# A change to a kernel

A Trainium2 kernel in raw Bass for eight cores. Each change is traced through the code before it is run; then its result is given, and at the end why.

## The inputs

From the reference program:

~~~python
kernel_name = 'mk_prb_d1_jaxref_1024_48b3e3'
def setup_inputs(seed: int = 0):
    np.random.seed(seed)
    _w = jnp.asarray
    def _L0_attn_setup():
        import jax, jax.numpy as jnp
        import numpy as np
        B, L, D, N = (2, 2048, 1024, 16)
        H = D // N
        THETA = 10000.0
        def apply_rope(x):
            l, h = (x.shape[-2], x.shape[-1])
            freqs = THETA ** (-jnp.arange(0, h, 2, dtype=jnp.float32) / h)
            ang = jnp.arange(l, dtype=jnp.float32)[:, None] * freqs
            cos, sin = (jnp.cos(ang), jnp.sin(ang))
            x_even = x[..., 0::2]
            x_odd = x[..., 1::2]
            out_even = cos * x_even - sin * x_odd
            out_odd = sin * x_even + cos * x_odd
            return jnp.stack((out_even, out_odd), axis=-1).reshape(x.shape)
        key = jax.random.key(seed)
        ks = jax.random.split(key, 9)
        s = 0.02
        return {'x': jax.random.normal(ks[0], (B, L, D), dtype=jnp.float32), 'Wq': jax.random.normal(ks[1], (D, D), dtype=jnp.float32) * s, 'bq': jax.random.normal(ks[2], (D,), dtype=jnp.float32) * s, 'Wk': jax.random.normal(ks[3], (D, D), dtype=jnp.float32) * s, 'bk': jax.random.normal(ks[4], (D,), dtype=jnp.float32) * s, 'Wv': jax.random.normal(ks[5], (D, D), dtype=jnp.float32) * s, 'bv': jax.random.normal(ks[6], (D,), dtype=jnp.float32) * s, 'Wo': jax.random.normal(ks[7], (D, D), dtype=jnp.float32) * s, 'bo': jax.random.normal(ks[8], (D,), dtype=jnp.float32) * s, 'scale': jnp.ones((1,), dtype=jnp.float32) * H ** (-0.5)}
    _L0_attn_in = _L0_attn_setup()
    def _L0_ffn_setup():
        import jax, jax.numpy as jnp
        import numpy as np
        THRESHOLD = 0.1
        key = jax.random.key(seed)
        k1, k2, k3 = jax.random.split(key, 3)
        B, S, D, E = (4, 4096, 1024, 8)
        inputs = jax.random.normal(k1, (B, S, D), dtype=jnp.float32)
        gate_w = jax.random.normal(k2, (D, E), dtype=jnp.float32) * 0.02
        gate_b = jnp.zeros((E,), dtype=jnp.float32)
        expert_w = jax.random.normal(k3, (E, D, D), dtype=jnp.float32) * 0.02
        expert_b = jnp.zeros((E, D), dtype=jnp.float32)
        return {'inputs': inputs, 'gate_w': gate_w, 'gate_b': gate_b, 'expert_w': expert_w, 'expert_b': expert_b}
    _L0_ffn_in = _L0_ffn_setup()
    _d = {
        "L0_attn_x": _L0_attn_in["x"],
        "L0_attn_Wq": _L0_attn_in["Wq"],
        "L0_attn_bq": _L0_attn_in["bq"],
        "L0_attn_Wk": _L0_attn_in["Wk"],
        "L0_attn_bk": _L0_attn_in["bk"],
        "L0_attn_Wv": _L0_attn_in["Wv"],
        "L0_attn_bv": _L0_attn_in["bv"],
        "L0_attn_Wo": _L0_attn_in["Wo"],
        "L0_attn_bo": _L0_attn_in["bo"],
        "L0_attn_scale": _L0_attn_in["scale"],
        "L0_ffn_gate_w": _L0_ffn_in["gate_w"],
        "L0_ffn_gate_b": _L0_ffn_in["gate_b"],
        "L0_ffn_expert_w": _L0_ffn_in["expert_w"],
        "L0_ffn_expert_b": _L0_ffn_in["expert_b"],
    }
    _x0 = _d["L0_attn_x"]
    _d["L0_attn_x"] = jax.random.normal(jax.random.fold_in(jax.random.key(seed), 1), (16, 2048, 1024), dtype=_x0.dtype)
    del _x0
    return _d
~~~

## The kernel

This version passes the check below. Parts that the changes do not touch are left out, as marked.

~~~python
import numpy as np
from contextlib import ExitStack
import concourse.bass as bass
import concourse.mybir as mybir
from concourse.bass_utils import run_bass_kernel_spmd
F32 = mybir.dt.float32
BF16 = mybir.dt.bfloat16
AF = mybir.ActivationFunctionType
ALU = mybir.AluOpType
AX = mybir.AxisListType
BC = 2
L = 2048
DM = 1024
NH = 16
HD = 64
NP = 8
NWIN = 4
NT = 16
NFC = 8
NQ = 4
NSLOT = 160
NBETWEEN = 10
LAG_V = 1
NFIRST = 4
LAG_T = 2
LAG_W = 9
WIN0 = (0, 2, 6, 12)
def moment_slot(m):
    return m // 20 if m % 20 == 16 else None
def slot_list():
    return [(dc, win, ds) for dc in range(NP) for win in range(NWIN) for ds in range(2 * win + 2)]
def tail_steps(s):
    out = [("moe", p // 8, p % 8, tt) for p in range(NBETWEEN, 15) for tt in range(NT)]
    lag = LAG_W if s == 0 else NT
    for k in range(NT + lag):
        if k < NT:
            out.append(("moe", 1, 7, k))
        if s == 0 and 0 <= k - LAG_T < NT:
            out.append(("ln", 0, 0, k - LAG_T))
        if k == 5 and s == 0:
            out.append(("bv", 1, 0, 0))
        if 0 <= k - lag < NT:
            out.append(("wo", 1, 8, k - lag))
    if s == 0:
        for tt in range(NT):
            out.append(("v0", 0, 0, tt))
        out.append(("bv", 0, 0, 0))
    for tt in range(NT):
        out.append(("wo", 0, 8, tt))
    return out
def group_numbers():
    num = {}
    for s in range(BC):
        for p in range(NBETWEEN):
            for tt in range(NT):
                num[(s, p // 8, p % 8, tt)] = len(num)
        for kind, icol, e, tt in tail_steps(s):
            if kind in ("moe", "wo"):
                num[(s, icol, e, tt)] = len(num)
    return num
def build_program():
    nc = bass.Bass("TRN2", target_bir_lowering=False, detect_race_conditions=False,
                   dynamic_dma_scratch_size=8192)
    def din(name, shape):
        return nc.dram_tensor(name, list(shape), F32, kind="ExternalInput").ap()
    x_d = din("x", (BC, L, DM))
    wqk_d = din("wqk", (4, 128, 4096))
    wv_d = din("wv", (2, 128, NFC * 512))
    wex_d = din("wex", (9, 2, 128, NFC * 512))
    gw_d = din("gw", (128, 64))
    bqk_d = din("bqk", (128, 16))
    bvz_d = din("bvz", (128, NFC * 9))
    ebx_d = din("ebx", (128, DM))
    gb_d = din("gb", (128, 128))
    ct_d = din("ct", (128, L))
    st_d = din("stb", (128, L))
    tri_d = din("tri", (128, 256))
    idn_d = din("idn", (128, 128))
    e32_d = din("e32", (128, 32))
    eye_d = din("eye", (32, 4))
    scl_d = din("scl", (128, 1))
    out_d = nc.dram_tensor("out", [BC, L, DM], F32, kind="ExternalOutput").ap()
    part_d = nc.dram_tensor("part", [BC, L, 512], F32, kind="Internal").ap()
    rec_d = nc.dram_tensor("rec", [BC * NP, 2 * L], BF16, kind="Internal").ap()
    es = ExitStack()
    def sb(name, shape, dt):
        return es.enter_context(nc.sbuf_tensor("s_" + name, list(shape), dt))
    def sem(name):
        return es.enter_context(nc.semaphore(name))
    xnT = sb("xnT", (128, NFC * L), BF16)
    qo = sb("qo", (128, NP * L), BF16)
    kT = sb("kT", (128, NP * L), BF16)
    kTf = kT[:, :].bitcast(F32)
    qof = qo[:, :].bitcast(F32)
    vh = sb("vh", (128, NT * DM), BF16)
    vhf = vh[:, :].bitcast(F32)
    R1 = sb("R1", (128, 8192), F32)
    Ct = R1[:, 0:2048]
    St = R1[:, 2048:4096]
    tc = [R1[:, 4096 + i * 512: 4608 + i * 512] for i in range(4)]
    wvf = R1[:, 4096:8192]
    stg = R1[:, 6144:8192].bitcast(BF16)
    W = [sb("w0", (128, 4096), BF16), sb("w1", (128, 4096), BF16)]
    Z = sb("Z", (128, 8192), BF16)
    SM = Z[:, 6144:8192].bitcast(F32)
    XS = sb("XS", (128, 2048), F32)
    sqb = XS[:, :].bitcast(BF16)
    rb = sqb[:, 2048:4096]
    XT = sb("XT", (128, 2048), BF16)
    XTf = XT[:, :].bitcast(F32)
    ta = [(tc[0], tc[1]), (XTf[:, 0:512], XTf[:, 512:1024])]
    lg = XTf[:, 0:128]
    ge = XTf[:, 128:256]
    gw1 = XTf[:, 256:384]
    idb = sb("idb", (128, 128), BF16)
    tri = sb("tri", (128, 256), BF16)
    gws = sb("gws", (128, 64), BF16)
    e32 = sb("e32", (128, 32), BF16)
    bvz = sb("bvz", (128, NFC * 9), BF16)
    ones = sb("ones", (32, 128), BF16)
    one32 = sb("one32", (128, 32), BF16)
    ebx = sb("ebx", (128, DM), BF16)
    aug = sb("aug", (128, L), BF16)
    bqk = sb("bqk", (128, 16), F32)
    gbt = sb("gbt", (128, 128), F32)
    eye = sb("eye", (32, 4), F32)
    scl = sb("scl", (128, 1), F32)
    st12 = sb("st12", (128, 24), F32)
    mvar = sb("mvar", (128, 2 * NT), F32)
    lr1 = sb("lr1", (128, NT), F32)
    lr2 = sb("lr2", (128, NT), F32)
    warm = sb("warm", (128, 1), F32)
    rstd = sb("rstd", (128, NT), F32)
    nmr = sb("nmr", (128, NT), F32)
    stat = sb("stat", (64, 16), F32)
    sthi = sb("sthi", (32, 16), F32)
    stm = sb("stm", (32, 8), F32)
    stp = sb("stp", (32, 4), F32)
    dg = sb("dg", (32, 16), BF16)
    negm = sb("negm", (128, 16), F32)
    g16 = sb("g16", (128, 16), F32)
    g16r = sb("g16r", (128, 16), F32)
    wcol = sb("wcol", (128, 128), F32)
    wbf = sb("wbf", (128, 128), BF16)
    RS = sb("RS", (128, 128), F32)
    RT = sb("RT", (128, 32), F32)
    RR = sb("RR", (128, 32), BF16)
    P = [es.enter_context(nc.psum_tensor("P%d" % i, [128, 512], F32)) for i in range(8)]
    OP, SP = P[6], P[7]
    AI = AF.Identity
    GN = group_numbers()
    SLOTS = slot_list()
    def pt(m, kp, h):
        o = ((m % 3) * 4 + kp * 2 + h) * 512
        return Z[:, o:o + 512]
    def x_tile(s, tt):
        if s == 0:
            src = kTf if tt < 8 else qof
            return src[:, (tt % 8) * 1024:(tt % 8 + 1) * 1024]
        if tt == 0:
            return XS[:, 0:1024]
        src = kTf if tt <= NP else vhf
        return src[:, (tt - 1) % NP * 1024:((tt - 1) % NP + 1) * 1024]
    def done_in(m):
        return range(m - 1, m + 1) if m % 2 else range(0)
    s_id = sem("id")
    s_gw = sem("gw_")
    s_cb = sem("cb")
    s_cf = sem("cf")
    s_ms = sem("ms")
    s_wf = [sem("wf%d" % i) for i in range(4)]
    s_wc = sem("wc")
    s_wv = [sem("wv0"), sem("wv1")]
    s_w = [sem("wl0"), sem("wl1")]
    s_cs = sem("cs")
    s_x = [sem("x%d" % i) for i in range(NT)]
    s_bn = sem("bn")
    s_ag = sem("ag")
    s_ep = sem("ep")
    s_va = sem("va")
    s_rs = sem("rs")
    s_nm = sem("nm")
    s_xn = sem("xn")
    s_tp = sem("tp")
    s_xt = sem("xt")
    s_vp = sem("vp")
    s_ve = sem("ve")
    s_gl = sem("gl")
    s_pe = sem("pe")
    s_po = sem("po")
    s_t1 = sem("t1")
    s_t2 = sem("t2")
    s_t3 = sem("t3")
    s_t4 = sem("t4")
    s_re = sem("re")
    s_ro = sem("ro")
    s_sq = sem("sq")
    s_mv = [sem("mv0"), sem("mv1")]
    s_sp = sem("sp_")
    s_sr = sem("sr")
    s_scl = sem("scl_")
    s_m1 = sem("m1")
    s_m2 = sem("m2")
    s_m3 = sem("m3")
    s_m4 = sem("m4")
    s_rt = sem("rt")
    s_dg = sem("dg_")
    s_nb = sem("nb")
    s_ng = sem("ng")
    s_g = sem("g_")
    s_gx = sem("gx")
    s_wb = sem("wb")
    s_wt = sem("wt")
    s_wa = sem("wa")
    s_sc = sem("sc")
    s_ex = sem("ex")
    s_mk = sem("mk")
    s_av = sem("av")
    s_ob = sem("ob")
    s_sm = sem("sm")
    s_sd = [sem("sd0"), sem("sd1")]
    s_ra = sem("ra")
    s_rr = sem("rr")
    s_rd = sem("rd")
    s_rb = sem("rb_")
    s_on = sem("on")
    s_mo = sem("mo")
    s_hf = sem("hf")
    s_ac = sem("ac")
    s_ax = [sem("ax%d" % i) for i in range(4)]
    s_ps = [sem("ps0"), sem("ps1")]
    s_pl = [sem("pl%d" % i) for i in range(4)]
    s_bz = sem("bz")
    s_eb = sem("eb")
    s_o1 = sem("o1")
    s_o0 = sem("o0")
    def half_no(s, t, qd, half):
        return ((s * 2 + t) * NQ + qd) * 2 + half
    def item_no(s, t, qd, win):
        return ((s * 2 + t) * NQ + qd) * NWIN + win
    def load_no(s, kind, icol, e):
        if kind == "qk":
            return s * 22 + e
        return s * 22 + (4 + icol * 8 + e if e < 8 else 21 - icol)
    def sent_to(w):
        n = w // 4
        return (n * 6 + (2, 0, 6, 0)[w % 4]) if w % 2 == 0 else n * 8 + (0, 4, 0, 8)[w % 4]
    def sum_rows(win):
        return ((0, 0), (0, 1)) if win == 0 else ((0, 0), (0, 1), (1, 0), (1, 1))
    def win_no(s, dc, win):
        return (s * NP + dc) * NWIN + win
    def tensor_program(t):
        def transposes(s, tt):
            n = s * NT + tt
            t.wait_ge(s_xn, n + 1)
            if n >= 2:
                t.wait_ge(s_xt, n - 1)
            bank = P[2 + tt % 2][:, :].bitcast(BF16)
            for fc in range(NFC):
                mm = t.transpose(bank[:, fc * 128:(fc + 1) * 128],
                                 XT[:, (tt % 2) * 1024 + fc * 128:(tt % 2) * 1024 + (fc + 1) * 128],
                                 idb[:, :])
            mm.then_inc(s_tp, 1)
        def v_group(s, half, tt):
            g = s * 32 + half * NT + tt
            if g >= 2:
                t.wait_ge(s_ve, g - 1)
            if tt == 0:
                if g > 0:
                    t.wait_ge(s_wv[half], 16 * (s + half))
                if half == 1:
                    t.wait_ge(s_ve, g)
            bank = P[4 + tt % 2]
            for fc in range(NFC):
                if g == 0:
                    t.wait_ge(s_wc, fc + 1)
                mm = t.matmul(bank[:, 0:512], xnT[:, fc * L + tt * 128: fc * L + (tt + 1) * 128],
                              Z[:, half * 4096 + fc * 512: half * 4096 + fc * 512 + 512],
                              start=(fc == 0), stop=(fc == NFC - 1))
            mm.then_inc(s_vp, 1)
        def gate(s, tt):
            if s > 0 and tt == 0:
                t.wait_ge(s_ob, win_no(s, 0, 0))
                t.wait_ge(s_sm, win_no(s, 0, 0))
            for fc in range(NFC):
                mm = t.matmul(P[7][:, tt * 8:(tt + 1) * 8],
                              xnT[:, fc * L + tt * 128: fc * L + (tt + 1) * 128],
                              gws[:, fc * 8:(fc + 1) * 8], start=(fc == 0), stop=(fc == NFC - 1))
            if tt == NT - 1:
                mm.then_inc(s_gl, 1)
        def stats(h):
            t.wait_ge(s_sq, h + 1)
            if h > 0:
                t.wait_ge(s_sr, h)
            o = (h % 2) * 2048
            for eo in range(2):
                for w2 in range(2):
                    mm = t.matmul(P[6][32 * w2:32 * w2 + 32, 0:512], e32[:, :],
                                  sqb[:, o + eo * 1024 + w2 * 512: o + eo * 1024 + w2 * 512 + 512],
                                  start=(eo == 0), stop=(eo == 1))
            mm.then_inc(s_sp, 1)
        def wait_weights(ld):
            t.wait_ge(s_w[ld % 2], 16 * (ld // 2 + 1))
        def group(s, icol, e, tt):
            g = GN[(s, icol, e, tt)]
            bank = P[g % 2]
            if tt == 0:
                wait_weights(load_no(s, "ex", icol, e))
            if g >= 2:
                t.wait_ge(s_ac, g - 1)
            wsl = W[load_no(s, "ex", icol, e) % 2]
            src = xnT if e < 8 else qo
            if e == 8:
                t.wait_ge(s_wa, 2 * (s + 1))
                t.wait_ge(s_eb, 2 - icol)
                t.matmul(bank[:, 0:512], aug[:, tt * 128:(tt + 1) * 128],
                         ebx[:, icol * 512:(icol + 1) * 512], start=True, stop=False)
                if icol == 1 and tt == 0:
                    t.wait_ge(s_on, NP * (s + 1))
            for fc in range(NFC):
                mm = t.matmul(bank[:, 0:512], src[:, fc * L + tt * 128: fc * L + (tt + 1) * 128],
                              wsl[:, fc * 512:(fc + 1) * 512],
                              start=(fc == 0 and e < 8), stop=(fc == NFC - 1))
                if fc == NFC - 1:
                    mm.then_inc(s_mo, 1)
                yield
        def two_groups(s, j):
            p, ta = 2 * j // NT, 2 * j % NT
            icol, e = p // 8, p % 8
            ld = load_no(s, "ex", icol, e)
            g = GN[(s, icol, e, ta)]
            if ta == 0:
                wait_weights(ld)
            if g >= 2:
                t.wait_ge(s_ac, g)
            def part(tt, fc, lo, start):
                return t.matmul(P[tt % 2][:, 0:512],
                                xnT[lo:lo + 64, fc * L + tt * 128: fc * L + (tt + 1) * 128],
                                W[ld % 2][lo:lo + 64, fc * 512:(fc + 1) * 512],
                                start=start and fc == 0, stop=not start and fc == NFC - 1)
            for fc in range(NFC):
                part(ta, fc, 0, True)
                mb = part(ta + 1, fc, 64, True)
                if fc == NFC - 1:
                    mb.then_inc(s_hf, 1)
                yield
            t.wait_ge(s_hf, s * NSLOT // 2 + j + 1)
            for fc in range(NFC):
                ma = part(ta, fc, 64, False)
                mb = part(ta + 1, fc, 0, False)
                if fc == NFC - 1:
                    ma.then_inc(s_mo, 1)
                    mb.then_inc(s_mo, 1)
                yield
        def scores(s, m, kp):
            dc, win, ds = SLOTS[m]
            mg = s * NSLOT + m
            kc = ds * 2 + kp
            off = max(0, (kc - 4 * win) * 128)
            if mg > 0:
                t.wait_ge(s_ex, 2 * (mg - 1) + kp + 1)
            for h in range(2):
                mm = t.matmul(P[2 + kp * 2 + h][:, off:512],
                              kT[h * 64:h * 64 + 64, dc * L + kc * 128: dc * L + (kc + 1) * 128],
                              qo[h * 64:h * 64 + 64, dc * L + win * 512 + off: dc * L + (win + 1) * 512],
                              start=True, stop=True)
            mm.then_inc(s_sc, 1)
        def values(s, m):
            dc, win, ds = SLOTS[m]
            mg = s * NSLOT + m
            if ds == 0 and win_no(s, dc, win) > 0:
                t.wait_ge(s_ob, win_no(s, dc, win))
                t.wait_ge(s_sm, win_no(s, dc, win))
            for kp in range(2):
                kc = ds * 2 + kp
                off = max(0, (kc - 4 * win) * 128)
                t.wait_ge(s_ex, 2 * mg + kp + 1)
                if kc >= 4 * win:
                    t.wait_ge(s_mk, win_no(s, dc, win) * 4 + kc - 4 * win + 1)
                vb = kc * DM + dc * 128
                for q in range(4):
                    t.matmul(OP[q * 32:q * 32 + 32, off:512], vh[:, vb + q * 32:vb + q * 32 + 32],
                             pt(m, kp, q // 2)[:, off:512], start=kc == 0, stop=kc == 4 * win + 3)
            for kp in range(2):
                kc = ds * 2 + kp
                off = max(0, (kc - 4 * win) * 128)
                for h in range(2):
                    r = h * 32 if win == 0 else kp * 64 + h * 32
                    mm = t.matmul(SP[r:r + 32, off:512], one32[:, :], pt(m, kp, h)[:, off:512],
                                  start=ds == 0 and (kp == 0 or win > 0),
                                  stop=ds == 2 * win + 1 and (kp == 1 or win > 0))
            last = ds == 2 * win + 1
            if last:
                mm.then_inc(s_av, 1)
        t.wait_ge(s_id, 16)
        for s in range(BC):
            if s == 0:
                for k in range(NT + LAG_V):
                    if k < NT:
                        transposes(0, k)
                    if k == LAG_V:
                        t.wait_ge(s_gw, 16)
                    if k >= LAG_V:
                        t.wait_ge(s_xt, k - LAG_V + 1)
                        v_group(0, 0, k - LAG_V)
                        gate(0, k - LAG_V)
                t.wait_ge(s_cb, 16 * 4)
                t.wait_ge(s_ms, 2)
            for tq in range(2):
                for qd in range(NQ):
                    ld = load_no(s, "qk", 0, tq * 2 + qd // 2)
                    if qd % 2 == 0:
                        wait_weights(ld)
                    for win in range(NWIN):
                        it = item_no(s, tq, qd, win)
                        b = (it % 2) * 2
                        if it >= 2:
                            t.wait_ge(s_t4, it - 1)
                        if s > 0 and tq == 0 and qd == 0:
                            t.wait_ge(s_ac, GN[(s - 1, 0, 8, NT - 1)] + 1)
                        for eo in range(2):
                            wo = ((qd % 2) * 2 + eo) * 1024
                            for fc in range(NFC):
                                mm = t.matmul(P[b + eo][:, 0:512],
                                              W[ld % 2][:, wo + fc * 128: wo + (fc + 1) * 128],
                                              xnT[:, fc * L + win * 512: fc * L + (win + 1) * 512],
                                              start=(fc == 0), stop=(fc == NFC - 1))
                            mm.then_inc(s_po if eo else s_pe, 1)
                        if win % 2 == 1:
                            h = half_no(s, tq, qd, win // 2)
                            if h > s * 16:
# ... lines 432 to 474 left out
            for kind, icol, e, tt in tail_steps(s):
# ... lines 476 to 482 left out
                elif kind == "v0":
                    t.wait_ge(s_xt, (s + 1) * NT + tt + 1)
                    v_group(s + 1, 0, tt)
                    gate(s + 1, tt)
                else:
                    wait_weights(load_no(s, "ex", icol, 8))
                    if icol == 1:
                        t.wait_ge(s_ob, win_no(s + 1, 0, 0))
                        t.wait_ge(s_sm, win_no(s + 1, 0, 0))
                    else:
                        t.wait_ge(s_eb, 1)
                    for fc in range(NFC):
# ... lines 495 to 498 left out
    def vector_program(v):
        def stats_of(s, tt, half):
            o = (tt % 2) * 12 + half * 6
            return v.bn_stats(st12[:, o:o + 6], x_tile(s, tt)[:, half * 512:(half + 1) * 512])
        def mean_of(s, tt):
            o = (tt % 2) * 12
            v.wait_ge(s_bn, s * NT + tt + 1)
            v.bn_aggr(mvar[:, tt * 2:tt * 2 + 2], st12[:, o:o + 12]).then_inc(s_ag, 1)
        def add_eps(s, tt):
            v.wait_ge(s_ag, s * NT + tt + 1)
            v.tensor_scalar(lr1[:, tt:tt + 1], mvar[:, tt * 2 + 1:tt * 2 + 2], 1e-5, None,
                            op0=ALU.add).then_inc(s_ep, 1)
        def invert(s, tt):
            v.wait_ge(s_ep, s * NT + tt + 1)
            v.reciprocal(lr2[:, tt:tt + 1], lr1[:, tt:tt + 1]).then_inc(s_va, 1)
        def moments(s, tt):
            v.wait_ge(s_x[tt], 16 * (s + 1))
            if s > 0 and tt == 0:
                v.wait_ge(s_nm, NT * s)
                v.wait_ge(s_rs, NT * s)
                v.wait_ge(s_xn, NT * s)
            stats_of(s, tt, 0)
            stats_of(s, tt, 1).then_inc(s_bn, 1)
            mean_of(s, tt)
            add_eps(s, tt)
            invert(s, tt)
        def shift(s, tt):
            v.wait_ge(s_rs, s * NT + tt + 1)
            v.tensor_scalar(nmr[:, tt:tt + 1], mvar[:, tt * 2:tt * 2 + 1], rstd[:, tt:tt + 1], -1.0,
                            op0=ALU.mult, op1=ALU.mult).then_inc(s_nm, 1)
        def v_out(s, half, tt):
            v.wait_ge(s_vp, s * 32 + half * NT + tt + 1)
            o = tt * DM + half * 512
            v.tensor_copy(vh[:, o:o + 512], P[4 + tt % 2][:, 0:512]).then_inc(s_ve, 1)
        def stat_max(h):
            tq = h // 8 % 2
            col = tq * 8 + h % 8
            v.wait_ge(s_sp, h + 1)
            if h >= 16:
                v.wait_ge(s_m2, h // 16)
            v.reduce_max(stat[:, col:col + 1], P[6][0:64, 0:512], axis=AX.X).then_inc(s_sr, 1)
        def evict(s, icol, e, tt):
            g = GN[(s, icol, e, tt)]
            a = R1[:, tt * 512:(tt + 1) * 512]
            bank = P[g % 2]
            v.wait_ge(s_mo, g + 1)
# ... lines 545 to 547 left out
            elif e < 8 or icol == 1:
                v.wait_ge(s_ac, GN[(s, icol, e - 1, tt)] + 1)
            else:
                a = kTf[:, tt * 512:(tt + 1) * 512]
                if tt % 4 == 0:
                    v.wait_ge(s_pl[tt // 4], 64 * (s + 1))
            if e < 8:
                v.scalar_tensor_tensor(a, bank[:, 0:512], wcol[:, tt * 8 + e: tt * 8 + e + 1], a,
                                       op0=ALU.mult, op1=ALU.add).then_inc(s_ac, 1)
            else:
                v.tensor_tensor(a, a, bank[:, 0:512], op=ALU.add).then_inc(s_ac, 1)
        def sums(s, dc, win):
            w = win_no(s, dc, win)
            o = (w % 2) * 512
            v.wait_ge(s_av, w + 1)
            if w >= 2:
                v.wait_ge(s_sd[w % 2], 16 * sent_to(w - 2))
            n = 64 if win == 0 else 128
            v.tensor_copy(SM[0:n, o:o + 512], SP[0:n, 0:512]).then_inc(s_sm, 1)
        def recip(s, dc):
            w = win_no(s, dc, 3)
            p = s * NP + dc
            v.wait_ge(s_sd[0], 16 * sent_to(w - 1))
            v.wait_ge(s_sd[1], 16 * sent_to(w))
            c = (p % 2) * 64
            v.tensor_tensor(RT[:, :], RS[:, c:c + 32], RS[:, c + 32:c + 64], op=ALU.add).then_inc(s_ra, 1)
            v.wait_ge(s_ra, p + 1)
            if p > 0:
                v.wait_ge(s_rd, 16 * p)
            with nc.allow_low_precision(reason="reciprocal in f32 internally, one rounding"):
                v.reciprocal(RR[:, :], RT[:, :]).then_inc(s_rr, 1)
        def scale_out(s, dc):
            p = s * NP + dc
            v.wait_ge(s_rb, 32 * (p + 1))
            v.wait_ge(s_ob, win_no(s, dc, 3) + 1)
            o = qo[:, dc * L:(dc + 1) * L]
            v.tensor_tensor(o, o, rb, op=ALU.mult).then_inc(s_on, 1)
        def scale_part(s, dc, half):
            if half == 0:
                v.wait_ge(s_rb, 32 * (s * NP + dc + 1))
                v.wait_ge(s_ob, win_no(s, dc, 3) + 1)
            o = qo[:, dc * L + half * 1024:dc * L + (half + 1) * 1024]
            mm = v.tensor_tensor(o, o, rb[:, half * 1024:(half + 1) * 1024], op=ALU.mult)
            if half == 1:
                mm.then_inc(s_on, 1)
        def mask(s, m, kp):
            dc, win, ds = SLOTS[m]
            kc = ds * 2 + kp
            if kc >= 4 * win:
                off = (kc - 4 * win) * 128
                v.wait_ge(s_ex, 2 * (s * NSLOT + m) + kp + 1)
                o = ((m % 3) * 4 + kp * 2) * 512
                blk = Z[:, o:o + 1024].rearrange("p (h c) -> p h c", h=2)[:, :, off:off + 128]
                v.tensor_tensor(blk, blk, tri[:, :].rearrange("p (h c) -> p h c", h=2),
                                op=ALU.mult).then_inc(s_mk, 1)
# ... lines 603 to 606 left out
        for s in range(BC):
            if s == 0:
                for i in range(NT + LAG_V + 3):
                    j = i - 1 if i > NFIRST else NT
                    if i < NT:
                        v.wait_ge(s_x[i], 16)
# ... lines 613 to 634 left out
            for tq in range(2):
                for qd in range(NQ):
                    bE = bqk[:, tq * 8 + qd * 2: tq * 8 + qd * 2 + 1]
                    bO = bqk[:, tq * 8 + qd * 2 + 1: tq * 8 + qd * 2 + 2]
                    for win in range(NWIN):
                        it = item_no(s, tq, qd, win)
                        E, O = P[(it % 2) * 2], P[(it % 2) * 2 + 1]
# ... lines 642 to 756 left out
    def scalar_program(sc):
        def root(s, tt):
            sc.wait_ge(s_va, s * NT + tt + 1)
            sc.activation(rstd[:, tt:tt + 1], lr2[:, tt:tt + 1], AF.Sqrt).then_inc(s_rs, 1)
        def normalise(s, tt):
            n = s * NT + tt
            b = tt % 2
            sc.wait_ge(s_nm, n + 1)
            if n >= 2:
                sc.wait_ge(s_tp, n - 1)
            sc.activation(XT[:, b * 1024:(b + 1) * 1024], x_tile(s, tt), AI,
                          bias=nmr[:, tt:tt + 1], scale=rstd[:, tt:tt + 1]).then_inc(s_xn, 1)
        def spread(s, tt):
            n = s * NT + tt
            sc.wait_ge(s_tp, n + 1)
            if s > 0:
                sc.wait_ge(s_mo, GN[(s - 1, 1, 7, tt)] + 1)
            sc.activation(xnT[:, :].rearrange("p (f l) -> p f l", f=NFC)[:, :, tt * 128:(tt + 1) * 128],
                          P[2 + tt % 2][:, :].bitcast(BF16).rearrange("p (f l) -> p f l", f=NFC),
                          AI).then_inc(s_xt, 1)
        def v_out(s, half, tt):
            sc.wait_ge(s_vp, s * 32 + half * NT + tt + 1)
            o = tt * DM + half * 512
            sc.activation(vh[:, o:o + 512], P[4 + tt % 2][:, 0:512], AI).then_inc(s_ve, 1)
        def scale_tables(s, win):
            sc.wait_ge(s_cf, 16 * 4)
            sc.wait_ge(s_t4, item_no(s, 0, NQ - 1, win) + 1)
            both = R1[:, 0:4096].rearrange("p (a l) -> p a l", a=2)[:, :, win * 512:(win + 1) * 512]
            sc.activation(both, both, AI, scale=scl[:, 0:1]).then_inc(s_scl, 1)
        def square(h):
            o = (h % 2) * 2048
            sc.wait_ge(s_ro, 2 * h + 2)
            if h >= 2:
                sc.wait_ge(s_sp, h - 1)
            if h == 16:
                sc.wait_ge(s_on, NP)
            sc.activation(sqb[:, o:o + 1024], stg[:, o:o + 1024], AF.Square)
            sc.activation(sqb[:, o + 1024:o + 2048], stg[:, o + 1024:o + 2048],
                          AF.Square).then_inc(s_sq, 1)
        def out_rows(s, dc, win):
            w = win_no(s, dc, win)
            sl = slice(dc * L + win * 512, dc * L + (win + 1) * 512)
            sc.wait_ge(s_av, w + 1)
            sc.activation(qo[:, sl], OP[:, 0:512], AI).then_inc(s_ob, 1)
# ... lines 801 to 807 left out
                    if NFIRST <= k < NT - 1:
                        root(0, k + 1)
                    if k < NT:
                        normalise(0, k)
                    if k >= 1:
                        spread(0, k - 1)
            for h in range(s * 16, s * 16 + 15):
                square(h)
                if h % 16 in (6, 7):
                    scale_tables(s, h % 2 * 2)
                    scale_tables(s, h % 2 * 2 + 1)
            for tt in range(NT):
                v_out(s, 1, tt)
                if tt == 1:
                    square(s * 16 + 15)
                if tt == 7:
                    sc.wait_ge(s_m4, s + 1)
                    sc.activation(stp[:, :], stp[:, :], AF.Sqrt).then_inc(s_rt, 1)
                if tt == 9:
                    sc.wait_ge(s_g, 8 * s + 3)
                    sc.activation(ge, lg, AF.Exp).then_inc(s_gx, 1)
            sc.wait_ge(s_ng, s + 1)
            for m in range(NSLOT):
                dc, win, ds = SLOTS[m]
                mg = s * NSLOT + m
                for kp in range(2):
                    off = max(0, (ds * 2 + kp - 4 * win) * 128)
                    sc.wait_ge(s_sc, 2 * mg + kp + 1)
                    for h in range(2):
                        c = dc * 2 + h
                        a = sc.activation(pt(m, kp, h)[:, off:512], P[2 + kp * 2 + h][:, off:512],
                                          AF.Exp, bias=negm[:, c:c + 1])
                    a.then_inc(s_ex, 1)
                if ds == 0 and m > 0:
                    pd, pw, _ = SLOTS[m - 1]
                    out_rows(s, pd, pw)
            out_rows(s, NP - 1, NWIN - 1)
            if s == 0:
                sc.wait_ge(s_va, 2 * NT)
                sc.activation(rstd[:, :], lr2[:, :], AF.Sqrt).then_inc(s_rs, NT)
                for k in range(NT + 1):
                    if k < NT:
                        normalise(1, k)
                    if k >= 1:
                        spread(1, k - 1)
                for tt in range(NT):
                    v_out(1, 0, tt)
    def pool_program(g):
        def load(ld, src):
            g.dma_start(out=W[ld % 2][:, :], in_=src).then_inc(s_w[ld % 2], 16)
        def load_expert(s, icol, e):
            load(load_no(s, "ex", icol, e), wex_d[e, icol])
        def load_v(half):
            g.dma_start(out=Z[:, half * 4096:(half + 1) * 4096], in_=wv_d[half]).then_inc(s_wv[half], 16)
        g.dma_start(out=idb[:, :], in_=idn_d).then_inc(s_id, 16)
        g.dma_start(out=gws[:, :], in_=gw_d).then_inc(s_gw, 16)
        for fc in range(NFC):
            if fc % 2 == 0:
                g.wait_ge(s_wf[fc // 2], 16)
            g.tensor_copy(Z[:, fc * 512:(fc + 1) * 512], wvf[:, fc * 512:(fc + 1) * 512]).then_inc(s_wc, 1)
        g.wait_ge(s_xn, 9)
        load(0, wqk_d[0])
        g.wait_ge(s_xn, 13)
        for dst, src in ((tri, tri_d), (e32, e32_d), (bvz, bvz_d), (ebx, ebx_d)):
            g.dma_start(out=dst[:, :], in_=src).then_inc(s_cb, 16)
        load(1, wqk_d[1])
        load_v(1)
        for s in range(BC):
            for tq in range(2):
                for qd in range(NQ):
                    for win in range(NWIN):
                        it = item_no(s, tq, qd, win)
                        h = half_no(s, tq, qd, win // 2)
                        so = (h % 2) * 2048 + (win % 2) * 512
                        g.wait_ge(s_t2, it + 1)
                        if h >= 2 and win % 2 == 0:
                            g.wait_ge(s_mv[h % 2], 16 * 8 * (h // 2))
                            g.wait_ge(s_sq, h - 1)
                        g.tensor_tensor(stg[:, so:so + 512], ta[it % 2][0], ta[it % 2][1],
                                        op=ALU.subtract).then_inc(s_re, 1)
                        g.wait_ge(s_t4, it + 1)
                        g.tensor_tensor(stg[:, so + 1024:so + 1536], tc[2], tc[3],
                                        op=ALU.add).then_inc(s_ro, 1)
                    if qd % 2 == 1:
                        g.wait_ge(s_po, item_no(s, tq, qd, NWIN - 1) + 1)
                        if tq == 0:
                            load(load_no(s, "qk", 0, 2 + qd // 2), wqk_d[2 + qd // 2])
                        else:
                            load_expert(s, 0, qd // 2)
            for m in range(NSLOT):
                for k in done_in(m):
                    if k % NT == NT - 1:
                        p = k // NT
                        g.wait_ge(s_mo, GN[(s, p // 8, p % 8, NT - 1)] + 1)
                        load_expert(s, (p + 2) // 8, (p + 2) % 8)
            for p in range(NBETWEEN, 16):
                if p == 13 and s == 0:
                    g.wait_ge(s_av, win_no(s, NP - 1, NWIN - 1) + 1)
                    load_v(0)
                    g.wait_ge(s_on, NP)
                    load_v(1)
                g.wait_ge(s_mo, GN[(s, p // 8, p % 8, NT - 1)] + 1)
                if p + 2 < 16:
                    load_expert(s, (p + 2) // 8, (p + 2) % 8)
                else:
                    load_expert(s, 15 - p, 8)
            if s == 0:
                g.wait_ge(s_mo, GN[(s, 1, 8, NT - 1)] + 1)
                load(22, wqk_d[0])
                g.wait_ge(s_mo, GN[(s, 0, 8, NT - 1)] + 1)
                load(23, wqk_d[1])
    def sync_program(y):
        def x_load(s, tt):
            y.dma_start(out=x_tile(s, tt),
                        in_=x_d[s, tt * 128:(tt + 1) * 128, :]).then_inc(s_x[tt], 16)
        def tables():
            y.dma_start(out=Ct, in_=ct_d).then_inc(s_cs, 16)
            y.dma_start(out=St, in_=st_d).then_inc(s_cs, 16)
        def acc_load(s, icol, tt):
            y.dma_start(out=R1[:, tt * 512:(tt + 1) * 512],
                        in_=x_d[s, tt * 128:(tt + 1) * 128,
                                icol * 512:(icol + 1) * 512]).then_inc(s_ax[tt // 4], 16)
        def send_sums(s, dc, win):
            w = win_no(s, dc, win)
            p = s * NP + dc
            o = (w % 2) * 512
            y.wait_ge(s_sm, w + 1)
            if w >= 8 and win == 0:
                y.wait_ge(s_rr, p - 1)
            for kp, h in sum_rows(win):
                c = (p % 2) * 64 + kp * 32 + h * 16 + win * 4
                r = kp * 64 + h * 32
                y.dma_start(out=RS[:, c:c + 4],
                            in_=SM[r:r + 1, o:o + 512].rearrange("o (p j) -> o p j", j=4)
                            ).then_inc(s_sd[w % 2], 16)
        def send_recip(s, dc):
            p = s * NP + dc
            y.wait_ge(s_rr, p + 1)
            y.dma_start(out=rec_d[p].rearrange("(c p j) -> p c j", c=8, j=4),
                        in_=RR[:, :].rearrange("p (c j) -> p c j", j=4)).then_inc(s_rd, 16)
        def spread_recip(s, dc):
            p = s * NP + dc
            y.wait_ge(s_rd, 16 * (p + 1))
            if p > 0:
                y.wait_ge(s_on, p)
            for h in range(2):
                y.dma_start(out=rb[h * 64:h * 64 + 64, :],
                            in_=rec_d[p:p + 1, h * L:(h + 1) * L].to_broadcast([64, L])
                            ).then_inc(s_rb, 16)
        for tt in range(NT):
            x_load(0, tt)
            if tt == 2:
                for i in range(4):
                    y.dma_start(out=wvf[:, i * 1024:(i + 1) * 1024],
                                in_=wv_d[0, :, i * 1024:(i + 1) * 1024]).then_inc(s_wf[i], 16)
        for dst, src in ((bqk, bqk_d), (gbt, gb_d), (eye, eye_d), (scl, scl_d)):
            y.dma_start(out=dst[:, :], in_=src).then_inc(s_cf, 16)
        tables()
        y.wait_ge(s_xn, NT)
        for s in range(BC):
            for tq in range(2):
                dst = qo if tq else kT
                for qd in range(NQ):
                    for half in range(2):
                        h = half_no(s, tq, qd, half)
                        y.wait_ge(s_ro, 2 * h + 2)
                        so = (h % 2) * 2048
                        for hh in range(4):
                            dc = qd * 2 + hh // 2
                            for eo in range(2):
                                r = (hh % 2) * 64 + eo * 32
                                y.dma_start(
                                    out=dst[r:r + 32, dc * L + half * 1024: dc * L + half * 1024 + 1024],
                                    in_=stg[hh * 32:hh * 32 + 32, so + eo * 1024: so + eo * 1024 + 1024]
                                ).then_inc(s_mv[h % 2], 16)
            y.wait_ge(s_mv[0], 16 * 8 * 8 * (s + 1))
            y.wait_ge(s_mv[1], 16 * 8 * 8 * (s + 1))
            y.wait_ge(s_sq, 16 * (s + 1))
            for tt in range(NT):
                acc_load(s, 0, tt)
            y.wait_ge(s_sp, 16 * (s + 1))
            if s == 0:
                x_load(1, 0)
            order = [(icol, e, tt) for icol in range(2) for e in range(8) for tt in range(NT)]
            for m in range(NSLOT):
                dc, win, ds = SLOTS[m]
                if ds == 0 and m > 0:
                    pd, pw, _ = SLOTS[m - 1]
                    send_sums(s, pd, pw)
                if dc > 0:
                    if WIN0[win] + ds == 0 and s == 0:
                        y.wait_ge(s_sc, 2 * m)
                        x_load(1, dc)
                    if WIN0[win] + ds == 7:
                        send_recip(s, dc - 1)
                    if WIN0[win] + ds == 9:
                        spread_recip(s, dc - 1)
                if m >= 2:
                    for k in done_in(m - 2):
                        icol, e, tt = order[k]
                        back = tt - 2 if (icol, e) == (0, 7) else tt + 14 if (icol, e) == (1, 0) else NT
                        if 0 <= back < NT:
                            y.wait_ge(s_ps[back % 2], 16 * (s * 8 + back // 2 + 1))
                            acc_load(s, 1, back)
                        if (icol, e) == (0, 7):
                            y.wait_ge(s_ac, GN[(s, 0, 7, tt)] + 1)
                            y.dma_start(out=part_d[s, tt * 128:(tt + 1) * 128, :],
                                        in_=R1[:, tt * 512:(tt + 1) * 512]).then_inc(s_ps[tt % 2], 16)
            y.wait_ge(s_sc, 2 * NSLOT * (s + 1))
            if s == 0:
                x_load(1, 8)
            send_sums(s, NP - 1, NWIN - 1)
            send_recip(s, NP - 1)
            spread_recip(s, NP - 1)
            def part_load(tt):
                y.dma_start(out=kTf[:, tt * 512:(tt + 1) * 512],
                            in_=part_d[s, tt * 128:(tt + 1) * 128, :]).then_inc(s_pl[tt // 4], 16)
            if s == 0:
                y.wait_ge(s_av, win_no(s, NP - 1, NWIN - 1) + 1)
                for tt in range(9, NT):
                    x_load(1, tt)
                y.wait_ge(s_xn, NT + NP + 1)
            for tt in range(NT):
                part_load(tt)
            for kind, icol, e, tt in tail_steps(s):
                if kind == "v0" and tt == 0:
                    y.wait_ge(s_o1, 16 * NT)
                    tables()
                elif kind == "wo":
                    y.wait_ge(s_ac, GN[(s, icol, 8, tt)] + 1)
                    src = R1 if icol else kTf
                    y.dma_start(out=out_d[s, tt * 128:(tt + 1) * 128, icol * 512:(icol + 1) * 512],
                                in_=src[:, tt * 512:(tt + 1) * 512]).then_inc(s_o1 if icol else s_o0, 16)
            y.wait_ge(s_o0, 16 * NT * (s + 1))
        y.wait_ge(s_o1, 16 * NT * BC)
    with nc.Block() as block:
        block.tensor(tensor_program)
        block.vector(vector_program)
        block.scalar(scalar_program)
        block.gpsimd(pool_program)
        block.sync(sync_program)
    es.close()
    return nc
def _host_inputs(L0_attn_Wq, L0_attn_bq, L0_attn_Wk, L0_attn_bk, L0_attn_Wv,
                 L0_attn_bv, L0_attn_Wo, L0_attn_bo, L0_attn_scale,
                 L0_ffn_gate_w, L0_ffn_gate_b, L0_ffn_expert_w, L0_ffn_expert_b):
    f32 = np.float32
    Wq, Wk, Wv, Wo = (np.asarray(a, f32) for a in (L0_attn_Wq, L0_attn_Wk, L0_attn_Wv, L0_attn_Wo))
    bq, bk, bv, bo = (np.asarray(a, f32) for a in (L0_attn_bq, L0_attn_bk, L0_attn_bv, L0_attn_bo))
    scale = np.asarray(L0_attn_scale, f32)
    gw = np.asarray(L0_ffn_gate_w, f32)
    gb = np.asarray(L0_ffn_gate_b, f32)
    ew = np.asarray(L0_ffn_expert_w, f32)
    eb = np.asarray(L0_ffn_expert_b, f32)
    def rows(qd, eo):
        return np.concatenate([(4 * qd + h) * HD + 2 * np.arange(32) + eo for h in range(4)])
    ins = {}
    wqk = np.zeros((4, 128, 4096), f32)
    bqk = np.zeros((128, 16), f32)
    for tq, (w, b) in enumerate(((Wk, bk), (Wq, bq))):
        for qd in range(NQ):
            for eo in range(2):
                idx = rows(qd, eo)
                img = w[idx].T.reshape(NFC, 128, 128).transpose(1, 0, 2).reshape(128, 1024)
                o = ((qd % 2) * 2 + eo) * 1024
                wqk[tq * 2 + qd // 2, :, o:o + 1024] = img
                bqk[:, tq * 8 + qd * 2 + eo] = b[idx]
    ins["wqk"] = wqk
    ins["bqk"] = bqk
    ins["wv"] = np.ascontiguousarray(Wv.T.reshape(NFC, 128, 2, 512).transpose(2, 1, 0, 3).reshape(2, 128, NFC * 512))
    wex = np.zeros((9, 2, 128, NFC * 512), f32)
    for e in range(9):
        m = ew[e] if e < 8 else Wo.T
        wex[e] = m.reshape(8, 128, 2, 512).transpose(2, 1, 0, 3).reshape(2, 128, NFC * 512)
    ins["wex"] = wex
    ins["gw"] = np.ascontiguousarray(gw.reshape(8, 128, 8).transpose(1, 0, 2).reshape(128, 64))
    bvz = np.zeros((128, NFC, 9), f32)
    bvz[:, :, 8] = bv.reshape(NFC, 128).T
    ins["bvz"] = bvz.reshape(128, NFC * 9)
    ebx = np.zeros((128, DM), f32)
    ebx[0:8] = eb
    ebx[8] = bo
    ins["ebx"] = ebx
    ins["gb"] = np.tile(gb.reshape(1, 8), (128, 16))
    ins["scl"] = np.repeat(scale.reshape(1, 1), 128, axis=0)
    freqs = 10000.0 ** (-np.arange(0, HD, 2, dtype=np.float64) / HD)
    ang = np.arange(L, dtype=np.float64)[:, None] * freqs[None, :]
    ins["ct"] = np.ascontiguousarray(np.tile(np.cos(ang).astype(f32).T, (4, 1)))
    ins["stb"] = np.ascontiguousarray(np.tile(np.sin(ang).astype(f32).T, (4, 1)))
    k_i = np.arange(128)
    tri = np.where(k_i[None, :] < k_i[:, None], f32(0.0), f32(1.0))
    ins["tri"] = np.concatenate([tri, tri], axis=1)
    ins["idn"] = np.eye(128, dtype=f32)
    ins["e32"] = np.where(k_i[:, None] // 32 == np.arange(32)[None, :], f32(1.0), f32(0.0))
    ins["eye"] = np.ascontiguousarray(np.eye(32, dtype=f32)[:, 0:4])
    return ins
def kernel(L0_attn_x, L0_attn_Wq, L0_attn_bq, L0_attn_Wk, L0_attn_bk,
           L0_attn_Wv, L0_attn_bv, L0_attn_Wo, L0_attn_bo, L0_attn_scale,
           L0_ffn_gate_w, L0_ffn_gate_b, L0_ffn_expert_w, L0_ffn_expert_b):
    x = np.ascontiguousarray(np.asarray(L0_attn_x, np.float32))
    shared = _host_inputs(L0_attn_Wq, L0_attn_bq, L0_attn_Wk, L0_attn_bk,
                          L0_attn_Wv, L0_attn_bv, L0_attn_Wo, L0_attn_bo,
                          L0_attn_scale, L0_ffn_gate_w, L0_ffn_gate_b,
                          L0_ffn_expert_w, L0_ffn_expert_b)
    nc = build_program()
    in_maps = []
    for c in range(8):
        m = dict(shared)
        m["x"] = x[2 * c:2 * c + 2]
        in_maps.append(m)
    res = run_bass_kernel_spmd(nc, in_maps, core_ids=list(range(8)))
    out = np.concatenate([res.results[c]["out"] for c in range(8)], axis=0)
    return out
~~~

## The check

Each version is built for the chip and then run in the instruction-level simulator with its race detector on. The run must end, and the outputs must be finite and agree with the reference within bounds. A version can fail by a data race, a semaphore race, a deadlock, NaN or inf, wrong values, a read of memory that it has not written, or a refusal by the build. The simulator fills memory that was never written with NaN and refuses most reads of bytes that still belong to an earlier tile.

## Change 1, to the kernel above

~~~diff
--- before.py
+++ after.py
@@ -1005,7 +1005,7 @@
                 if m >= 2:
                     for k in done_in(m - 2):
                         icol, e, tt = order[k]
-                        back = tt - 2 if (icol, e) == (0, 7) else tt + 14 if (icol, e) == (1, 0) else NT
+                        back = tt - 8 if (icol, e) == (0, 7) else tt + 8 if (icol, e) == (1, 0) else NT
                         if 0 <= back < NT:
                             y.wait_ge(s_ps[back % 2], 16 * (s * 8 + back // 2 + 1))
                             acc_load(s, 1, back)
~~~

### Trace

1. The diff has one hunk, one line in `sync_program`. `back` becomes `tt - 8` for pass (0, 7) and `tt + 8` for pass (1, 0), in place of `tt - 2` and `tt + 14`. It touches the `R1` slice that `acc_load(s, 1, back)` overwrites, the waits on `s_ps[0]` and `s_ps[1]`, and the increments of `s_ax`. No shape, bank or buffer size changes.

2. Coverage. `order[k]` gives (0, 7, tt) for k = 112..127 and (1, 0, tt) for k = 128..143. In pass (0, 7), tt = 0..7 give a negative `back` and no load. tt = 8..15 give 0..7. In pass (1, 0), tt = 0..7 give 8..15, and tt = 8..15 give 16 and above, so nothing. Each of the 16 slices is loaded exactly once, so the total increments of each `s_ax` stay the same.

3. Do the later loads starve the accumulator and stop the kernel? `done_in(m - 2)` puts k = 120, 121 at m = 123 and k = 126, 127 at m = 129. Loads 8..11 come with k = 128..131, at m = 131 and 133; loads 12..15 at m = 135 and 137. Group (1, 0, 8) has k = 136 and belongs to slots 136 and 137. The waits that the sync queue passes up to m = 133 do not depend on group 136. Group 140 compares in the same way with m = 137. The lines of `evict` that wait for `s_ax` are left out, but the loads precede the groups that would use them. No cycle appears in the printed lines.

4. Are the slices free when loaded? The store of slice tt is issued after `y.wait_ge(s_ac, GN[(s, 0, 7, tt)] + 1)`, so its eviction is done. Slice 0 is stored at k = 112 and loaded at k = 120; slice 8 is stored at k = 120 and loaded at k = 128. Issue order is right. Each load must also follow the store's read of `R1`, and the `s_ps` wait is placed there for that.

5. The `s_ps` wait in the old form, s = 0: at tt = 2, `back` = 0, the wait is `s_ps[0] >= 16`. The only even store issued is tt = 0, since store 2 follows the wait in the same trip. At tt = 4 the wait is 32 and stores 0 and 2 are issued. The threshold always equals everything issued on that semaphore, so only complete transfers satisfy it.

6. The new form, first trip: k = 120, tt = 8, `back` = 0, wait `s_ps[0] >= 16`. Even stores already issued are tt = 0, 2, 4 and 6, with 64 increments possible. Was any completed earlier by another wait? For tt = 0..7 `back` is negative, so no `s_ps` wait ran. The `s_ac` waits between stores order evictions, not DMA completions. All four can be in flight, and the value 16 can be made from parts of several.

7. A middle trip: tt = 12, `back` = 4, wait `s_ps[0] >= 48`; issued even stores are 0, 2, 4, 6, 8, 10, up to 96. At k = 134, `back` = 14, the wait is 128 and all eight even stores are issued, so the last wait is exact. The odd semaphore behaves alike: at tt = 9 the wait is 16 with stores 1, 3, 5, 7 issued.

8. Does being on one sync queue order those completions? The Trainium skill's page "DMA: Bandwidth & Descriptors" states that two DMAs in flight sharing one semaphore can let a wait pass early, because the later DMA's engine completions fill the count, and that completion is not FIFO per issuing engine. So `s_ps[0] >= 16` does not show that store 0 finished.

9. Consequence: `acc_load(0, 1, 0)`, which writes `R1[:, 0:512]`, is issued behind an ambiguous wait that does not show store 0 finished. The later `part_load` into `kTf` remains covered, since the final waits for `back` = 14 and 15 reach 128 on both semaphores and precede it. For s = 1 the base of 128 shifts all thresholds and the same ambiguity returns.

10. Weighing: coverage and progress hold. The wait for `back` = 0 can be met by increments of four different stores on every schedule's program order. The ambiguous wait is met before the load it guards, so a semaphore race is the forecast.

Verdict before the run: it fails with a semaphore race (chance of passing: 8 in 100).

### Result

The version failed with a semaphore race.

~~~text
SemaphoreRace: SP (I-24257) waits for semaphore $190 ps0 >= 16, which can be met by SP (I-24231) (incremented it to 16) and also by SP (I-24250) (incremented it to 64): on hardware the wait may pass after either.
~~~

## Trying a fix

Step 6 found this: the wait `ps0 >= 16` guards the load with `back` = 0, and the increments to 16 and to 64 belong to stores 0 and 6. One cure is to give each wait a semaphore free of other unfinished stores; eight semaphores supply that and keep the distance of eight slices.

~~~diff
--- before.py
+++ after.py
@@ -229,5 +229,5 @@
     s_ac = sem("ac")
     s_ax = [sem("ax%d" % i) for i in range(4)]
-    s_ps = [sem("ps0"), sem("ps1")]
+    s_ps = [sem("ps%d" % i) for i in range(8)]
     s_pl = [sem("pl%d" % i) for i in range(4)]
     s_bz = sem("bz")
@@ -1008,10 +1008,10 @@
                         back = tt - 8 if (icol, e) == (0, 7) else tt + 8 if (icol, e) == (1, 0) else NT
                         if 0 <= back < NT:
-                            y.wait_ge(s_ps[back % 2], 16 * (s * 8 + back // 2 + 1))
+                            y.wait_ge(s_ps[back % 8], 16 * (s * 2 + back // 8 + 1))
                             acc_load(s, 1, back)
                         if (icol, e) == (0, 7):
                             y.wait_ge(s_ac, GN[(s, 0, 7, tt)] + 1)
                             y.dma_start(out=part_d[s, tt * 128:(tt + 1) * 128, :],
-                                        in_=R1[:, tt * 512:(tt + 1) * 512]).then_inc(s_ps[tt % 2], 16)
+                                        in_=R1[:, tt * 512:(tt + 1) * 512]).then_inc(s_ps[tt % 8], 16)
             y.wait_ge(s_sc, 2 * NSLOT * (s + 1))
             if s == 0:
~~~

Before store `tt` = 8 is issued, the same trip waits for store 0 on `s_ps[0]`, so no semaphore has two stores unfinished. Stores 8 to 15 are awaited with `back` = 8 to 15, and the counts of 32 carry exactly into `s` = 1. The printed declarations come to 100 semaphores and the patch adds six. The left-out `s_ax` waits remain the main risk, since the loads now come later. Chance of passing: 90 in 100.

The patched version passed the check.

The pass confirms that one semaphore per unfinished store removes the ambiguity, and that the later reloads and the left-out `s_ax` waits still work together; the patched version was not run on a chip. The patch cures the fault and adds no wait. The distance of eight slices stays, at the price of six more semaphores. The three edits were tested only together.

## Why change 1 failed

The deciding rule is in the Trainium skill's page "DMA: Bandwidth & Descriptors": completion is not FIFO per issuing engine, and a later DMA's engine increments can fill an earlier one's count. Before the change, the short distance protected these lines: each reload's threshold equalled everything issued on its semaphore. Whether `part_d` would come out corrupt on a chip was not run.

The trace in hindsight. The forecast was right. Steps 6 and 8 decided it and hold: the count of stores already issued, and the rule that DMAs from one issuing engine need not complete in the order of issue. Step 3 left the `s_ax` lines of `evict` unseen, and said so; the patched version keeps the same `back` distances, so its pass settles the doubt about progress. No race on `R1` was reported; in the patched version each reload waits for its own slice's store.

To carry over. When a change moves waits later relative to DMAs that share a semaphore, recount how many increments are already issued at each wait; the threshold must equal that total, or each increment beyond it must be ordered after the increments that the wait counts. Where neither holds, a semaphore for each in-flight transfer removes the ambiguity.
